# First full version of a fused conditioned linear plus top-1 expert FFN: on-chip routing, fp16 hi/lo weight splitting, and a two-deep gather/compute/scatter pipeline over 23 slot tiles in raw Bass

A Trainium2 kernel in raw Bass, reviewed for correctness before it was run.

## The reference

~~~python
import numpy as np
import jax
import jax.numpy as jnp
def _softmax(x, axis=-1):
    return jax.nn.softmax(x, axis=axis)
def _gelu(x):
    return jax.nn.gelu(x, approximate=True)
def _silu(x):
    return jax.nn.silu(x)
def _sigmoid(x):
    return jax.nn.sigmoid(x)
def _layernorm(x, axis=-1, eps=1e-05):
    m = jnp.mean(x, axis=axis, keepdims=True)
    v = jnp.var(x, axis=axis, keepdims=True)
    return (x - m) / jnp.sqrt(v + eps)
def _scatter_add(tgt, idx, src, axis=0):
    return tgt.at[idx].add(src)
def _segment_sum(src, seg, n):
    return jax.ops.segment_sum(src, seg, n)
kernel_name = 'mk_adaln_ffn_d1_seqx_r4_291817'
def setup_inputs(seed: int=0):
    np.random.seed(seed)
    _w = jnp.asarray
    def _rec_inputs():
        import jax
        import jax.numpy as jnp
        _rk = jax.random.key(seed)
        x = 7.22e-05 + 1 * jax.random.normal(jax.random.fold_in(_rk, 1), (2, 1024, 256), jnp.float32)
        _lenS = 1024 - jax.random.randint(jax.random.fold_in(_rk, 7), (2,), 0, max(1, 1024 // 4) + 1, jnp.int32)
        _lenS2 = 1024 - jax.random.randint(jax.random.fold_in(_rk, 8), (2,), 0, max(1, 1024 // 4) + 1, jnp.int32)
        cond_8 = jax.random.uniform(jax.random.fold_in(_rk, 11), (2, 8), jnp.float32, 0.0, 0.999837)
        return (x, cond_8)
    x, cond_8 = _rec_inputs()
    def _L0_cond_setup():
        import jax, jax.numpy as jnp
        import numpy as np
        key = jax.random.key(seed)
        k1, k2, k3, k4, k5 = jax.random.split(key, 5)
        B, N, T, O, G = (32, 64, 256, 256, 8)
        x = jax.random.normal(k1, (B, N, T), dtype=jnp.float32)
        y = jax.random.uniform(k2, (B, G), dtype=jnp.float32)
        weight = jax.random.normal(k3, (G, O, T), dtype=jnp.float32) * (1.0 / np.sqrt(T))
        mask = jax.random.uniform(k4, (O, T), dtype=jnp.float32)
        bias = jax.random.normal(k5, (O,), dtype=jnp.float32)
        return {'x': x, 'y': y, 'weight': weight, 'mask': mask, 'bias': bias}
    _L0_cond_all = _L0_cond_setup()
    _L0_cond_in = {k: v for k, v in _L0_cond_all.items() if k in ('weight', 'mask', 'bias')}
    del _L0_cond_all
    def _L0_ffn_setup():
        import jax, jax.numpy as jnp
        import numpy as np
        B, S, D, H, E = (4, 512, 256, 1024, 8)
        key = jax.random.key(seed)
        ks = jax.random.split(key, 8)
        s_d = 1.0 / np.sqrt(D)
        s_h = 1.0 / np.sqrt(H)
        return {'x': jax.random.normal(ks[0], (B, S, D), dtype=jnp.float32), 'gate_w': jax.random.uniform(ks[1], (E, D), jnp.float32, -s_d, s_d), 'gate_b': jax.random.uniform(ks[2], (E,), jnp.float32, -s_d, s_d), 'w1': jax.random.uniform(ks[3], (E, H, D), jnp.float32, -s_d, s_d), 'b1': jax.random.uniform(ks[4], (E, H), jnp.float32, -s_d, s_d), 'w2': jax.random.uniform(ks[5], (E, D, H), jnp.float32, -s_h, s_h), 'b2': jax.random.uniform(ks[6], (E, D), jnp.float32, -s_h, s_h)}
    _L0_ffn_all = _L0_ffn_setup()
    _L0_ffn_in = {k: v for k, v in _L0_ffn_all.items() if k in ('gate_w', 'gate_b', 'w1', 'b1', 'w2', 'b2')}
    del _L0_ffn_all
    return {'x': x, 'cond_8': cond_8, 'L0_cond_weight': _L0_cond_in['weight'], 'L0_cond_mask': _L0_cond_in['mask'], 'L0_cond_bias': _L0_cond_in['bias'], 'L0_ffn_gate_w': _L0_ffn_in['gate_w'], 'L0_ffn_gate_b': _L0_ffn_in['gate_b'], 'L0_ffn_w1': _L0_ffn_in['w1'], 'L0_ffn_b1': _L0_ffn_in['b1'], 'L0_ffn_w2': _L0_ffn_in['w2'], 'L0_ffn_b2': _L0_ffn_in['b2']}
def reference(x, cond_8, L0_cond_weight, L0_cond_mask, L0_cond_bias, L0_ffn_gate_w, L0_ffn_gate_b, L0_ffn_w1, L0_ffn_b1, L0_ffn_w2, L0_ffn_b2):
    import jax
    import jax.numpy as jnp
    def _L0_cond_ref(x, y, weight, mask, bias):
        import jax, jax.numpy as jnp
        import numpy as np
        masked_w = weight * mask[None, :, :]
        w_bot = jnp.einsum('bg,got->bot', y, masked_w)
        return jnp.einsum('bnt,bot->bno', x, w_bot) + bias
    def _L0_ffn_ref(x, gate_w, gate_b, w1, b1, w2, b2):
        import jax, jax.numpy as jnp
        import numpy as np
        B, S, D, H, E = (4, 512, 256, 1024, 8)
        b, s, d = x.shape
        xf = x.reshape(-1, d)
        logits = xf @ gate_w.T + gate_b
        top1 = jnp.argmax(logits, axis=-1)
        out = jnp.zeros_like(xf)
        n_experts = w1.shape[0]
        for e in range(n_experts):
            h = jax.nn.relu(xf @ w1[e].T + b1[e])
            y = h @ w2[e].T + b2[e]
            out = out + jnp.where((top1 == e)[:, None], y, jnp.zeros((), y.dtype))
        return out.reshape(b, s, d)
    x = x + _L0_ffn_ref(_L0_cond_ref(x, cond_8, L0_cond_weight, L0_cond_mask, L0_cond_bias), L0_ffn_gate_w, L0_ffn_gate_b, L0_ffn_w1, L0_ffn_b1, L0_ffn_w2, L0_ffn_b2)
    return x
_drawn_inputs = setup_inputs
def setup_inputs(seed=0):
    import zlib
    import numpy as np
    out = dict(_drawn_inputs(seed))
    spreads = {}
    factors = {'L0_ffn_b1': 4.216, 'L0_ffn_b2': 3.278}
    for name, (base, spread) in spreads.items():
        noise = np.random.default_rng([zlib.crc32(name.encode()), seed]).standard_normal(out[name].shape)
        drawn = base * np.exp(spread * noise) if base else spread * noise
        out[name] = jnp.asarray(drawn.astype(out[name].dtype))
    for name, factor in factors.items():
        out[name] = (out[name] * factor).astype(out[name].dtype)
    return out
~~~

## The kernel

A first version; none has passed the check yet.

The kernel forms the two per-batch conditioned weights, folds the gate into the same matmul, and computes features and logits for 2048 tokens in one pass. It then sorts tokens by expert on chip into 23 padded tiles of 128 slots, so each tile runs only its own expert. Weights and activations are split into fp16 high and low halves, and three fp16 products replace one fp32 product. Four engines run a hand-synchronised software pipeline with gather, transpose, layer 1, layer 2, residual and scatter, most of its buffers double.

~~~python
from contextlib import ExitStack
import concourse.bass as bass
from concourse import mybir
ALU = mybir.AluOpType
ACT = mybir.ActivationFunctionType
AX = mybir.AxisListType
F32 = mybir.dt.float32
F16 = mybir.dt.float16
BF16 = mybir.dt.bfloat16
I32 = mybir.dt.int32
P = 128
B, S, D = 2, 1024, 256
E, H, G = 8, 1024, 8
TOK = B * S
TT = TOK // P
TPB = S // P
KD = D // P
KH = H // P
SLOT_TILES = TOK // P + E - 1
ST = SLOT_TILES + 1
RW = D + E
WE = 2 * D * H // P
W1E = D * H // P
CW = KD * D
WSCALE = 64.0
RAW_RING = 2
def build(nc, x_t, x_rows, cond_y, cond_w, cond_mask, cond_bias, gate_t, gate_b, w_all, b1_t, b2, out):
    xf_rows = nc.dram_tensor("xf_rows", [TOK, D], F32, kind="Internal").ap()
    with ExitStack() as ctx:
        def sb(name, shape, dt=F32):
            return ctx.enter_context(nc.sbuf_tensor(name, shape, dt))
        def sem(name):
            return ctx.enter_context(nc.semaphore(name))
        wsplit = sb("wsplit", [P, E, 2, WE], F16)
        shared = sb("shared", [P, RAW_RING * WE])
        rows = sb("rows", [P, TT * RW])
        early = sb("early", [P, 2 * CW + 2 * KD * RW + CW])
        xT = wsplit[:, E - 2, :, :].rearrange("p a n -> p (a n)").bitcast(F32).rearrange("p (k n) -> p k n", k=KD)
        condw = wsplit[:, E - 1, :, :].rearrange("p a n -> p (a n)").bitcast(F32).rearrange("p (g n) -> p g n", g=G)
        raw = shared[:, :].rearrange("p (r n) -> p r n", r=RAW_RING)
        w1s = shared[:, 0:2 * W1E].bitcast(F16).rearrange("p (b a n) -> p b a n", b=2, a=2)
        act_f = shared[:, 2 * W1E:2 * W1E + KH * P]
        hT = shared[:, 2 * W1E + KH * P:2 * W1E + 3 * KH * P].bitcast(F16).rearrange(
            "p (b a n) -> p b a n", b=2, a=2)
        xfl = rows[:, :].rearrange("p (t n) -> p t n", n=RW)
        diag = rows[:, 0:G * P].rearrange("p (g n) -> p g n", g=G)
        b2_all = rows[:, 0:E * D].rearrange("p (e n) -> p e n", e=E)
        wbot = early[:, 0:2 * CW].rearrange("p (b k n) -> p b k n", b=B, k=KD)
        rhs = early[:, 2 * CW:2 * CW + 2 * KD * RW].rearrange("p (b k n) -> p b k n", b=B, k=KD)
        mask = early[:, 2 * CW + 2 * KD * RW:]
        oh_slot = early[:, 0:TT * P // 2].bitcast(BF16).rearrange("p (t n) -> p t n", t=TT)
        y_all = sb("y_all", [P, B * G])
        gate = sb("gate", [P, KD, E])
        bias_col = sb("bias_col", [P, KD])
        bias_mat = sb("bias_mat", [P, KD, P])
        row_bias = sb("row_bias", [P, RW])
        gate_bias = sb("gate_bias", [P, E])
        b1_raw = sb("b1_raw", [P, E, KH])
        b1_s = sb("b1_s", [P, E, KH])
        ident = sb("ident", [P, P])
        ones = sb("ones", [P, P])
        before = sb("before", [P, P], BF16)
        ones_h = sb("ones_h", [P, P], BF16)
        iota_r = sb("iota_r", [P, P], BF16)
        e_less_8 = sb("e_less_8", [P, E])
        tile_no = sb("tile_no", [P, ST])
        tile_at = sb("tile_at", [P, ST])
        tok_tile = sb("tok_tile", [P, TT])
        part_no = sb("part_no", [P, 1])
        best = sb("best", [P, TT])
        pick = sb("pick", [P, TT, E])
        first = sb("first", [P, TT])
        oh = sb("oh", [P, E, TT], BF16)
        count = sb("count", [P, E])
        per_tile = sb("per_tile", [P, E * TT])
        upto = sb("upto", [P, E, TT])
        padded_i = sb("padded_i", [P, 2, E], I32)
        padded = sb("padded", [P, E])
        ends = sb("ends", [P, E])
        offs = sb("offs", [P, 3, E])
        place = sb("place", [P, E, TT])
        slot_f = sb("slot_f", [P, TT])
        slot_i = sb("slot_i", [P, 3, TT], I32)
        slot_lo = sb("slot_lo", [P, TT])
        slot_hi = sb("slot_hi", [P, TT])
        sel = sb("sel", [P, TT, ST])
        tok_rhs = sb("tok_rhs", [P, TT, 2 * ST], BF16)
        tok_f = sb("tok_f", [P, 2 * ST])
        tok_sum = sb("tok_sum", [P, ST])
        tok_of_slot = sb("tok_of_slot", [P, ST], I32)
        past = sb("past", [P, ST, E])
        tile_e = sb("tile_e", [P, ST])
        tile_expert = sb("tile_expert", [P, ST], I32)
        xg = sb("xg", [P, 2, D])
        res = sb("res", [P, 2, D])
        xs = sb("xs", [P, 2, 2, D], F16)
        psum = ctx.enter_context(nc.psum_tensor("psum", [P, 8, 512], F32))
        ps_cond, ps_prefix, ps_xT = psum[:, 0, :], psum[:, 0, 0:E * TT], psum[:, 0, 0:D]
        ps_wT = [psum[:, 1, :], psum[:, 2, :]]
        ps_count, ps_tok = psum[:, 1, 0:E * TT], psum[:, 2, 0:2 * ST]
        ps_gate = psum[:, 3, 0:2 * KD * E + E]
        ps_rows = [psum[:, 4 + n, 0:RW] for n in range(4)]
        ps_h = [[psum[:, 1 + 2 * n + q, :] for q in range(2)] for n in range(2)]
        ps_y = [psum[:, 5 + n, 0:D] for n in range(2)]
        ld_y, ld_mask, ld_small, ld_b1, ld_b2 = map(sem, ["ld_y", "ld_mask", "ld_small", "ld_b1", "ld_b2"])
        ld_cw = [sem(f"ld_cw{n}") for n in range(4)]
        ld_x = [sem(f"ld_x{n}") for n in range(B)]
        ld_raw = [sem(f"ld_raw{e}") for e in range(E)]
        consts = sem("consts")
        pool_step = sem("pool_step")
        diag_ready = sem("diag_ready")
        cond_acc = sem("cond_acc")
        cond_ps = sem("cond_ps")
        wbot_ready = sem("wbot_ready")
        wT_ps = sem("wT_ps")
        wT_ready = sem("wT_ready")
        bias_ready = sem("bias_ready")
        gate_ps = sem("gate_ps")
        rhs_ready = sem("rhs_ready")
        rows_ps = sem("rows_ps")
        rows_ready = sem("rows_ready")
        rows_stored = sem("rows_stored")
        hi_ready = sem("hi_ready")
        split_ready = sem("split_ready")
        oh_ready = sem("oh_ready")
        rank_ps = sem("rank_ps")
        dve_step = sem("dve_step")
        tok_rhs_ready = sem("tok_rhs_ready")
        tok_ps = sem("tok_ps")
        routed = sem("routed")
        x_in = [sem(f"x_in{n}") for n in range(2)]
        res_in = [sem(f"res_in{n}") for n in range(2)]
        res_ready = sem("res_ready")
        xT_ps = sem("xT_ps")
        xhi_ready = sem("xhi_ready")
        xlo_ready = sem("xlo_ready")
        w1_ready = sem("w1_ready")
        h_ps = sem("h_ps")
        h_sum = sem("h_sum")
        hhi_ready = sem("hhi_ready")
        hlo_ready = sem("hlo_ready")
        y_ps = sem("y_ps")
        y_ready = sem("y_ready")
        stored = [sem(f"stored{n}") for n in range(2)]
        N_CONST = 9
        block = ctx.enter_context(nc.Block())
        @block.sync
        def _(sp):
            sp.dma_start(y_all[:, :], cond_y.partition_broadcast(P)).then_inc(ld_y, 16)
            for n in range(4):
                sp.dma_start(condw[:, 2 * n:2 * n + 2, :], cond_w[n]).then_inc(ld_cw[n], 16)
                if n == 0:
                    sp.dma_start(mask, cond_mask).then_inc(ld_mask, 16)
            for b in range(B):
                sp.dma_start(xT[:, :, b * S:(b + 1) * S], x_t[:, :, b * S:(b + 1) * S]).then_inc(ld_x[b], 16)
            for e in range(E):
                if e >= RAW_RING:
                    sp.wait_ge(split_ready, e - RAW_RING + 1)
                sp.dma_start(raw[:, e % RAW_RING, :], w_all[e]).then_inc(ld_raw[e], 16)
            sp.wait_ge(routed, 1)
            sp.wait_ge(rows_stored, 64)
            sp.dma_start(b2_all, b2.partition_broadcast(P)).then_inc(ld_b2, 16)
        @block.gpsimd
        def _(pool):
            g = nc.gpsimd
            g.memset(ident[:, :], 0.0).then_inc(pool_step, 1)
            g.memset(ones[:, :], 1.0).then_inc(consts, 1)
            g.memset(ones_h[:, :], 1.0).then_inc(pool_step, 1)
            pool.wait_ge(pool_step, 2)
            g.affine_select(out=ident[:, :], in_=ident[:, :], compare_op=ALU.not_equal, fill=1.0, base=0,
                            pattern=[[-1, P]], channel_multiplier=1).then_inc(consts, 1)
            g.affine_select(out=before[:, :], in_=ones_h[:, :], compare_op=ALU.is_gt, fill=0.0, base=0,
                            pattern=[[1, P]], channel_multiplier=-1).then_inc(consts, 1)
            def iota(t, pattern, base=0, cm=0):
                g.iota(t, pattern, base=base, channel_multiplier=cm,
                       allow_small_or_imprecise_dtypes=True).then_inc(consts, 1)
            iota(iota_r[:, :], [[1, P]])
            iota(e_less_8[:, :], [[1, E]], base=-E)
            iota(tile_no[:, :], [[1, ST]])
            iota(tile_at[:, :], [[P, ST]])
            iota(tok_tile[:, :], [[1, TT]], base=-TT)
            iota(part_no[:, :], [[0, 1]], cm=1)
            g.memset(xg[:, :, :], 0.0).then_inc(pool_step, 1)
            g.memset(res[:, :, :], 0.0).then_inc(pool_step, 1)
            for n in range(4):
                pool.wait_ge(rows_ready, 4 * n + 4)
                pool.dma_start(xf_rows[4 * n * P:(4 * n + 4) * P, :].rearrange("(t p) d -> p t d", p=P),
                               xfl[:, 4 * n:4 * n + 4, 0:D]).then_inc(rows_stored, 16)
            def gather_x(i):
                if i >= 2:
                    pool.wait_ge(xT_ps, i - 1)
                g.indirect_dma_start(xg[:, i % 2, :], None, xf_rows,
                                     bass.IndirectOffsetOnAxis(ap=tok_of_slot[:, i:i + 1], axis=0),
                                     bounds_check=TOK - 1, oob_is_err=False).then_inc(x_in[i % 2], 16)
            def gather_res(i):
                if i >= 2:
                    pool.wait_ge(stored[i % 2], 16 * (i // 2))
                g.indirect_dma_start(res[:, i % 2, :], None, x_rows,
                                     bass.IndirectOffsetOnAxis(ap=tok_of_slot[:, i:i + 1], axis=0),
                                     bounds_check=TOK - 1, oob_is_err=False).then_inc(res_in[i % 2], 16)
            def add_b2(i):
                e = pool.value_load(tile_expert[0:1, i:i + 1], min_val=0, max_val=E - 1)
                pool.wait_ge(res_in[i % 2], 16 * (i // 2 + 1))
                g.tensor_tensor(res[:, i % 2, :], res[:, i % 2, :],
                                b2_all[:, bass.ds(e, 1), :].rearrange("p a n -> p (a n)"), ALU.add).then_inc(res_ready, 1)
            def scatter(i):
                pool.wait_ge(y_ready, i + 1)
                g.indirect_dma_start(out, bass.IndirectOffsetOnAxis(ap=tok_of_slot[:, i:i + 1], axis=0),
                                     res[:, i % 2, :], None,
                                     bounds_check=TOK - 1, oob_is_err=False).then_inc(stored[i % 2], 16)
            pool.wait_ge(pool_step, 4)
            pool.wait_ge(rows_stored, 64)
            pool.wait_ge(routed, 1)
            gather_x(0)
            gather_x(1)
            gather_res(0)
            pool.wait_ge(ld_b2, 16)
            add_b2(0)
            for i in range(SLOT_TILES):
                if i + 2 < SLOT_TILES:
                    gather_x(i + 2)
                if i + 1 < SLOT_TILES:
                    gather_res(i + 1)
                    add_b2(i + 1)
                scatter(i)
            for n in range(2):
                pool.wait_ge(stored[n], 16 * ((SLOT_TILES - n + 1) // 2))
        @block.scalar
        def _(act):
            a = nc.scalar
            act.dma_start(gate[:, :, :], gate_t).then_inc(ld_small, 16)
            act.dma_start(bias_col[:, :], cond_bias.rearrange("(k p) -> p k", p=P),
                          allow_slow_non_contiguous=True).then_inc(ld_small, 16)
            act.dma_start(row_bias[:, 0:D], cond_bias.partition_broadcast(P)).then_inc(ld_small, 16)
            act.dma_start(gate_bias[:, :], gate_b.partition_broadcast(P)).then_inc(ld_small, 16)
            act.dma_start(b1_raw[:, :, :], b1_t).then_inc(ld_b1, 16)
            act.wait_ge(consts, 2)
            act.wait_ge(ld_y, 16)
            for n in range(G):
                a.mul(diag[:, n, :], ident[:, :], y_all[:, G + n:G + n + 1]).then_inc(diag_ready, 1)
            act.wait_ge(ld_b1, 16)
            a.mul(b1_s[:, :, :], b1_raw[:, :, :], WSCALE).then_inc(bias_ready, 1)
            for b in range(B):
                act.wait_ge(wT_ps, b + 1)
                a.copy(rhs[:, b, :, 0:D], ps_wT[b].rearrange("p (k n) -> p k n", k=KD)).then_inc(wT_ready, 1)
            def weights_hi(e):
                act.wait_ge(ld_raw[e], 16)
                for q in range(4):
                    n = WE // 4
                    last = a.mul(wsplit[:, e, 0, q * n:(q + 1) * n], raw[:, e % RAW_RING, q * n:(q + 1) * n], WSCALE)
                last.then_inc(hi_ready, 1)
            for e in range(E):
                if e == E - 2:
                    act.wait_ge(rows_ps, TT)
                weights_hi(e)
            def x_hi(i, b):
                act.wait_ge(xT_ps, i + 1)
                if not isinstance(i, int) or i >= 2:
                    act.wait_ge(h_ps, 2 * i - 2)
                a.copy(xs[:, b, 0, :], ps_xT).then_inc(xhi_ready, 1)
            def h_hi(i, b):
                if not isinstance(i, int) or i >= 2:
                    act.wait_ge(y_ps, i - 1)
                for q in range(2):
                    act.wait_ge(h_sum, 2 * i + q + 1)
                    a.activation(hT[:, b, 0, q * 512:(q + 1) * 512], act_f[:, q * 512:(q + 1) * 512],
                                 ACT.Relu).then_inc(hhi_ready, 1)
            x_hi(0, 0)
            x_hi(1, 1)
            h_hi(0, 0)
            def tile(i, b):
                x_hi(i + 1, 1 - b)
                h_hi(i, b)
            tile(1, 1)
            with act.Fori(1, (SLOT_TILES - 1) // 2) as j:
                tile(2 * j, 0)
                tile(2 * j + 1, 1)
            h_hi(SLOT_TILES - 1, (SLOT_TILES - 1) % 2)
        @block.vector
        def _(dve):
            v = nc.vector
            step = [0]
            def then(ins):
                ins.then_inc(dve_step, 1)
                step[0] += 1
                dve.wait_ge(dve_step, step[0])
            dve.wait_ge(ld_y, 16)
            acc = wbot[:, 0, :, :].rearrange("p k n -> p (k n)")
            for n in range(G):
                if n % 2 == 0:
                    dve.wait_ge(ld_cw[n // 2], 16)
                if n == 0:
                    then(v.tensor_scalar(acc, condw[:, 0, :], y_all[:, 0:1], None, ALU.mult))
                else:
                    then(v.scalar_tensor_tensor(acc, condw[:, n, :], y_all[:, n:n + 1], acc, ALU.mult, ALU.add))
            dve.wait_ge(ld_mask, 16)
            v.tensor_tensor(acc, acc, mask, ALU.mult).then_inc(wbot_ready, 1)
            dve.wait_ge(cond_ps, 1)
            v.tensor_tensor(wbot[:, 1, :, :].rearrange("p k n -> p (k n)"), ps_cond, mask, ALU.mult).then_inc(wbot_ready, 1)
            dve.wait_ge(ld_small, 64)
            dve.wait_ge(consts, 1)
            for k in range(KD):
                last = v.tensor_scalar(bias_mat[:, k, :], ones[:, :], bias_col[:, k:k + 1], None, ALU.mult)
            last.then_inc(bias_ready, 1)
            dve.wait_ge(gate_ps, 1)
            v.tensor_copy(rhs[:, :, :, D:RW], ps_gate[:, 0:2 * KD * E].rearrange("p (b k e) -> p b k e", b=B, k=KD)).then_inc(rhs_ready, 1)
            then(v.tensor_tensor(row_bias[:, D:RW], ps_gate[:, 2 * KD * E:], gate_bias[:, :], ALU.add))
            def weights_lo(e):
                dve.wait_ge(hi_ready, e + 1)
                for q in range(4):
                    n = WE // 4
                    last = v.scalar_tensor_tensor(wsplit[:, e, 1, q * n:(q + 1) * n],
                                                  raw[:, e % RAW_RING, q * n:(q + 1) * n], WSCALE,
                                                  wsplit[:, e, 0, q * n:(q + 1) * n], ALU.mult, ALU.subtract)
                last.then_inc(split_ready, 1)
            for t in range(TT):
                dve.wait_ge(rows_ps, t + 1)
                v.tensor_tensor(xfl[:, t, :], ps_rows[t % 4], row_bias[:, :], ALU.add).then_inc(rows_ready, 1)
                if t == 7:
                    weights_lo(0)
            logits = xfl[:, :, D:RW]
            def over_e(t):
                return t.unsqueeze(2).to_broadcast([P, TT, E])
            e_bc = e_less_8[:, :].unsqueeze(1).to_broadcast([P, TT, E])
            dve.wait_ge(rows_ready, TT)
            dve.wait_ge(consts, N_CONST)
            then(v.tensor_reduce(best[:, :], logits, AX.X, ALU.max))
            then(v.tensor_tensor(pick[:, :, :], logits, over_e(best[:, :]), ALU.is_equal))
            then(v.tensor_tensor(pick[:, :, :], pick[:, :, :], e_bc, ALU.mult))
            then(v.tensor_reduce(first[:, :], pick[:, :, :], AX.X, ALU.min))
            v.tensor_tensor(oh[:, :, :].rearrange("p e t -> p t e"), e_bc, over_e(first[:, :]),
                            ALU.is_equal).then_inc(oh_ready, 1)
            dve.wait_ge(rank_ps, 1)
            then(v.tensor_copy(per_tile[:, :], ps_count))
            v.tensor_reduce(count[:, :], per_tile[:, :].rearrange("p (e t) -> p e t", e=E), AX.X, ALU.add)
            upto_f = upto[:, :, :].rearrange("p e t -> p (e t)")
            then(v.tensor_tensor_scan(upto_f, ones[:, 0:E * TT], per_tile[:, :], 0.0, ALU.mult, ALU.add))
            then(v.tensor_scalar(padded_i[:, 0, :], count[:, :], float(P - 1), None, ALU.add))
            then(v.tensor_scalar(padded_i[:, 1, :], padded_i[:, 0, :], -P, None, ALU.bitwise_and))
            then(v.tensor_copy(padded[:, :], padded_i[:, 1, :]))
            v.tensor_tensor(offs[:, 1, :], upto[:, :, TT - 1], count[:, :], ALU.subtract)
            then(v.tensor_tensor_scan(ends[:, :], ones[:, 0:E], padded[:, :], 0.0, ALU.mult, ALU.add))
            then(v.tensor_tensor(offs[:, 0, :], ends[:, :], padded[:, :], ALU.subtract))
            then(v.tensor_tensor(offs[:, 2, :], offs[:, 0, :], offs[:, 1, :], ALU.subtract))
            place_f = place[:, :, :].rearrange("p e t -> p (e t)")
            then(v.tensor_tensor(place_f, upto_f, per_tile[:, :], ALU.subtract))
            then(v.tensor_tensor(place_f, ps_prefix, place_f, ALU.add))
            then(v.tensor_tensor(place[:, :, :], place[:, :, :], offs[:, 2, :].unsqueeze(2).to_broadcast([P, E, TT]), ALU.add))
            then(v.tensor_tensor(place[:, :, :], place[:, :, :], oh[:, :, :], ALU.mult))
            then(v.tensor_reduce(slot_f[:, :], place[:, :, :].rearrange("p e t -> p t e"), AX.X, ALU.add))
            then(v.tensor_copy(slot_i[:, 0, :], slot_f[:, :]))
            v.tensor_scalar(slot_i[:, 1, :], slot_i[:, 0, :], P - 1, None, ALU.bitwise_and)
            then(v.tensor_scalar(slot_i[:, 2, :], slot_i[:, 0, :], 7, None, ALU.logical_shift_right))
            v.tensor_copy(slot_lo[:, :], slot_i[:, 1, :])
            then(v.tensor_copy(slot_hi[:, :], slot_i[:, 2, :]))
            then(v.tensor_tensor(sel[:, :, :], tile_no[:, :].unsqueeze(1).to_broadcast([P, TT, ST]),
                                 slot_hi[:, :].unsqueeze(2).to_broadcast([P, TT, ST]), ALU.is_equal))
            v.tensor_scalar(tok_rhs[:, :, 0:ST], sel[:, :, :], part_no[:, 0:1], None, ALU.mult)
            v.tensor_tensor(tok_rhs[:, :, ST:2 * ST], sel[:, :, :],
                            tok_tile[:, :].unsqueeze(2).to_broadcast([P, TT, ST]), ALU.mult).then_inc(tok_rhs_ready, 1)
            for t in range(TT):
                v.tensor_scalar(oh_slot[:, t, :], iota_r[:, :], slot_lo[:, t:t + 1], None, ALU.is_equal).then_inc(tok_rhs_ready, 1)
            then(v.tensor_tensor(past[:, :, :], ends[:, :].unsqueeze(1).to_broadcast([P, ST, E]),
                                 tile_at[:, :].unsqueeze(2).to_broadcast([P, ST, E]), ALU.is_le))
            then(v.tensor_reduce(tile_e[:, :], past[:, :, :], AX.X, ALU.add))
            v.tensor_scalar(tile_expert[:, :], tile_e[:, :], float(E - 1), None, ALU.min)
            dve.wait_ge(tok_ps, 1)
            then(v.tensor_copy(tok_f[:, :], ps_tok))
            then(v.scalar_tensor_tensor(tok_sum[:, :], tok_f[:, ST:2 * ST], float(P), tok_f[:, 0:ST], ALU.mult, ALU.add))
            v.tensor_scalar(tok_of_slot[:, :], tok_sum[:, :], float(TOK), None, ALU.add).then_inc(routed, 1)
            for e in range(1, E):
                weights_lo(e)
            dve.wait_ge(split_ready, E)
            dve.wait_ge(routed, 1)
            dve.wait_ge(bias_ready, 2)
            def expert(i):
                return dve.value_load(tile_expert[0:1, bass.ds(i, 1)], min_val=0, max_val=E - 1)
            def w1_copy(i, b):
                e = expert(i)
                if not isinstance(i, int) or i >= 2:
                    dve.wait_ge(h_ps, 2 * i - 2)
                v.tensor_copy(w1s[:, b, :, :], wsplit[:, bass.ds(e, 1), :, 0:W1E].rearrange("p o a n -> p (o a) n")).then_inc(w1_ready, 1)
            def x_lo(i, b):
                dve.wait_ge(xhi_ready, i + 1)
                v.tensor_tensor(xs[:, b, 1, :], ps_xT, xs[:, b, 0, :], ALU.subtract).then_inc(xlo_ready, 1)
            def add_b1(i, b):
                e = expert(i)
                for q in range(2):
                    dve.wait_ge(h_ps, 2 * i + q + 1)
                    if not isinstance(i, int) or i >= 1:
                        dve.wait_ge(hhi_ready, 2 * i + q - 1)
                        dve.wait_ge(hlo_ready, 2 * i + q - 1)
                    bias = b1_s[:, bass.ds(e, 1), q * 4:q * 4 + 4].rearrange("p o k -> p (o k)").unsqueeze(2).to_broadcast([P, 4, P])
                    v.tensor_tensor(act_f[:, q * 512:(q + 1) * 512].rearrange("p (k n) -> p k n", k=4),
                                    ps_h[b][q].rearrange("p (k n) -> p k n", k=4), bias, ALU.add).then_inc(h_sum, 1)
            def h_lo(i, b):
                for q in range(2):
                    dve.wait_ge(hhi_ready, 2 * i + q + 1)
                    v.scalar_tensor_tensor(hT[:, b, 1, q * 512:(q + 1) * 512], act_f[:, q * 512:(q + 1) * 512], 0.0,
                                           hT[:, b, 0, q * 512:(q + 1) * 512], ALU.max, ALU.subtract).then_inc(hlo_ready, 1)
            def y_out(i, b):
                dve.wait_ge(y_ps, i + 1)
                dve.wait_ge(res_ready, i + 1)
                v.scalar_tensor_tensor(res[:, b, :], ps_y[b], 1.0 / (WSCALE * WSCALE), res[:, b, :],
                                       ALU.mult, ALU.add).then_inc(y_ready, 1)
            w1_copy(0, 0)
            x_lo(0, 0)
            def tile(i, b, first=False, last=False):
                if not last:
                    w1_copy(i + 1, 1 - b)
                add_b1(i, b)
                if not last:
                    x_lo(i + 1, 1 - b)
                h_lo(i, b)
                if not first:
                    y_out(i - 1, 1 - b)
            tile(0, 0, first=True)
            tile(1, 1)
            with dve.Fori(1, (SLOT_TILES - 1) // 2) as j:
                tile(2 * j, 0)
                tile(2 * j + 1, 1)
            tile(SLOT_TILES - 1, (SLOT_TILES - 1) % 2, last=True)
            y_out(SLOT_TILES - 1, (SLOT_TILES - 1) % 2)
        @block.tensor
        def _(pe):
            t_ = nc.tensor
            for n in range(G):
                pe.wait_ge(diag_ready, n + 1)
                if n % 2 == 0:
                    pe.wait_ge(ld_cw[n // 2], 16)
                last = t_.matmul(ps_cond, diag[:, n, :], condw[:, n, :], start=(n == 0), stop=(n == G - 1))
            last.then_inc(cond_ps, 1)
            pe.wait_ge(ld_small, 64)
            pe.wait_ge(bias_ready, 2)
            for b in range(B):
                pe.wait_ge(wbot_ready, b + 1)
                for kt in range(KD):
                    for ko in range(KD):
                        last = t_.transpose(ps_wT[b][:, kt * D + ko * P:kt * D + ko * P + P],
                                            wbot[:, b, ko, kt * P:kt * P + P], ident[:, :])
                last.then_inc(wT_ps, 1)
            for b in range(B):
                for kt in range(KD):
                    at = (b * KD + kt) * E
                    for ko in range(KD):
                        t_.matmul(ps_gate[:, at:at + E], wbot[:, b, ko, kt * P:kt * P + P], gate[:, ko, :],
                                  start=(ko == 0), stop=(ko == KD - 1))
            for ko in range(KD):
                last = t_.matmul(ps_gate[:, 2 * KD * E:], bias_mat[:, ko, :], gate[:, ko, :],
                                 start=(ko == 0), stop=(ko == KD - 1))
            last.then_inc(gate_ps, 1)
            pe.wait_ge(rhs_ready, 1)
            for t in range(TT):
                b = t // TPB
                if t % TPB == 0:
                    pe.wait_ge(ld_x[b], 16)
                    pe.wait_ge(wT_ready, b + 1)
                if t >= 4:
                    pe.wait_ge(rows_ready, t - 3)
                for k in range(KD):
                    last = t_.matmul(ps_rows[t % 4], xT[:, k, t * P:(t + 1) * P], rhs[:, b, k, :],
                                     start=(k == 0), stop=(k == KD - 1))
                last.then_inc(rows_ps, 1)
            pe.wait_ge(oh_ready, 1)
            oh_f = oh[:, :, :].rearrange("p e t -> p (e t)")
            t_.matmul(ps_prefix, before[:, :], oh_f, start=True, stop=True)
            t_.matmul(ps_count, ones_h[:, :], oh_f, start=True, stop=True).then_inc(rank_ps, 1)
            for t in range(TT):
                pe.wait_ge(tok_rhs_ready, t + 2)
                last = t_.matmul(ps_tok, oh_slot[:, t, :], tok_rhs[:, t, :], start=(t == 0), stop=(t == TT - 1))
            last.then_inc(tok_ps, 1)
            pe.wait_ge(routed, 1)
            def transpose_x(i, b, turn):
                pe.wait_ge(x_in[b], 16 * turn)
                if not isinstance(i, int) or i >= 1:
                    pe.wait_ge(xlo_ready, i)
                for k in range(KD):
                    last = t_.transpose(ps_xT[:, k * P:(k + 1) * P], xg[:, b, k * P:(k + 1) * P], ident[:, :])
                last.then_inc(xT_ps, 1)
            def layer1(i, b):
                pe.wait_ge(w1_ready, i + 1)
                pe.wait_ge(xlo_ready, i + 1)
                if not isinstance(i, int) or i >= 2:
                    pe.wait_ge(h_sum, 2 * i - 2)
                for c in range(KH):
                    o = ps_h[b][c // 4][:, (c % 4) * P:(c % 4 + 1) * P]
                    for k in range(KD):
                        for wp, xp in ((0, 0), (0, 1), (1, 0)):
                            last = t_.matmul(o, w1s[:, b, wp, k * H + c * P:k * H + (c + 1) * P],
                                             xs[:, b, xp, k * P:(k + 1) * P],
                                             start=(k + wp + xp == 0), stop=(k == KD - 1 and wp == 1))
                    if c % 4 == 3:
                        last.then_inc(h_ps, 1)
            def layer2(i, b):
                e = pe.value_load(tile_expert[0:1, bass.ds(i, 1)], min_val=0, max_val=E - 1)
                pe.wait_ge(hlo_ready, 2 * i + 2)
                if not isinstance(i, int) or i >= 2:
                    pe.wait_ge(y_ready, i - 1)
                for c in range(KH):
                    for hp, wp in ((0, 0), (0, 1), (1, 0)):
                        last = t_.matmul(ps_y[b], hT[:, b, hp, c * P:(c + 1) * P],
                                         wsplit[:, bass.ds(e, 1), wp, W1E + c * D:W1E + (c + 1) * D].rearrange("p o n -> p (o n)"),
                                         start=(c + hp + wp == 0), stop=(c == KH - 1 and hp == 1))
                last.then_inc(y_ps, 1)
            transpose_x(0, 0, 1)
            layer1(0, 0)
            transpose_x(1, 1, 1)
            layer1(1, 1)
            transpose_x(2, 0, 2)
            layer2(0, 0)
            with pe.Fori(1, (SLOT_TILES - 1) // 2) as j:
                layer1(2 * j, 0)
                transpose_x(2 * j + 1, 1, j + 1)
                layer2(2 * j - 1, 1)
                layer1(2 * j + 1, 1)
                transpose_x(2 * j + 2, 0, j + 2)
                layer2(2 * j, 0)
            n = SLOT_TILES - 1
            layer1(n, n % 2)
            layer2(n - 1, 1 - n % 2)
            layer2(n, n % 2)
def kernel(x, cond_8, L0_cond_weight, L0_cond_mask, L0_cond_bias, L0_ffn_gate_w, L0_ffn_gate_b,
           L0_ffn_w1, L0_ffn_b1, L0_ffn_w2, L0_ffn_b2):
    import numpy as np
    import concourse.bacc as bacc
    from concourse.bass_utils import run_bass_kernel_spmd
    def c(a):
        return np.ascontiguousarray(a)
    x, y, cw, cm, cb, gw, gb, w1, b1, w2, b2 = map(np.asarray, (
        x, cond_8, L0_cond_weight, L0_cond_mask, L0_cond_bias, L0_ffn_gate_w, L0_ffn_gate_b,
        L0_ffn_w1, L0_ffn_b1, L0_ffn_w2, L0_ffn_b2))
    rows = x.reshape(TOK, D)
    w1_l = w1.transpose(0, 2, 1).reshape(E, KD, P, H).transpose(0, 2, 1, 3).reshape(E, P, W1E)
    w2_l = w2.transpose(0, 2, 1).reshape(E, KH, P, D).transpose(0, 2, 1, 3).reshape(E, P, W1E)
    arrays = {
        "x_t": c(rows.T.reshape(KD, P, TOK).transpose(1, 0, 2)),
        "x_rows": c(rows),
        "cond_y": c(y.reshape(B * G)),
        "cond_w": c(cw.reshape(4, 2, KD, P, D).transpose(0, 3, 1, 2, 4).reshape(4, P, 2, CW)),
        "cond_mask": c(cm.reshape(KD, P, D).transpose(1, 0, 2).reshape(P, CW)),
        "cond_bias": c(cb),
        "gate_t": c(gw.T.reshape(KD, P, E).transpose(1, 0, 2)),
        "gate_b": c(gb),
        "w_all": c(np.concatenate([w1_l, w2_l], axis=2)),
        "b1_t": c(b1.reshape(E, KH, P).transpose(2, 0, 1)),
        "b2": c(b2),
    }
    nc = bacc.Bacc("TRN2", target_bir_lowering=False, num_devices=1)
    args = [nc.dram_tensor(n, a.shape, mybir.dt.from_np(a.dtype), kind="ExternalInput").ap() for n, a in arrays.items()]
    out = nc.dram_tensor("out", (TOK, D), F32, kind="ExternalOutput").ap()
    build(nc, *args, out)
    r = run_bass_kernel_spmd(nc, [arrays], core_ids=[0])
    return r.results[0]["out"].reshape(B, S, D)
~~~

## The check

The check is the build for the chip, then a run in the instruction-level simulator with its race detector on. The run must end, and the outputs must be finite and agree with the reference within bounds. The ways it can end:

A. it passes
B. a data race: two accesses to the same memory (SBUF, PSUM or DRAM) that nothing orders, a PSUM bank conflict among them
C. a semaphore race: a wait that different increments can meet, or an increment or clear that is not ordered with a wait and can change what the wait sees
D. deadlock or hang: instructions wait on each other for ever, whether the build finds the cycle, the simulator stops, or the run times out
E. NaN or inf turns up in an output or on the way
F. wrong values: finite, but they differ from the reference by more than the check allows
G. a read of memory that was never written or still holds another tile's data, or an access out of bounds
H. the build refuses the kernel: no space, an operand or instruction that the hardware rules do not allow, or a check of the builder such as low-precision accumulation
I. the chip stops the program with an error

## The review, before the run

**SBUF aliases**
- `diag`, `xfl` and `b2_all` share `rows`. DVE writes `xfl` after `cond_ps`. The `b2` load waits `routed` and `rows_stored` 64, so both the logits reads and the stores are done.
- `xT` and `condw` live in `wsplit[6]` and `wsplit[7]`. ACT waits `rows_ps, TT` before `weights_hi(6)`. DVE's `condw` reads reach that point through `wbot_ready`.
- `oh_slot` covers `wbot`, whose last PE reader is behind `gate_ps`.
- `w1s`, `act_f` and `hT` cover `raw`. DVE waits `split_ready, E`, and ACT first writes `hT` after `h_sum`.
- The raw ring waits `split_ready` at e-1. `weights_lo(0)` at t == 7 releases e=2 and the rest follow routing, so there is no cycle.

**PSUM**
- Bank 0 passes from `ps_cond` to `ps_prefix` to `ps_xT`. `transpose_x(i)` waits `xlo_ready >= i`, and `x_lo` runs after `xhi_ready`, so PE, ACT and DVE never meet there.
- `ps_h` uses banks 1–4, `ps_y` banks 5–6 and rows banks 4–7. Layer 1 waits `h_sum >= 2i-2` and layer 2 waits `y_ready >= i-1`.
- Several start groups share one bank (`ps_gate`, `ps_wT`, `ps_h`). Each closes before the next opens. The Trainium skill, "PSUM — Partial Sum Buffer", says a start clears bits and not data, so finished groups survive.

**Counts**
- `consts` receives 1+1+1+6 = 9, which equals `N_CONST`.
- `Fori(1, 11)` covers tiles 2..21, with 0, 1 and 22 peeled. PE transposes 0..22, and turn `i//2+1` holds on every trip.
- `h_ps`, `h_sum`, `hhi_ready` and `hlo_ready` each gain 2 per tile. `2i+q-1` is exactly tile i-1, half q.
- Final `stored` waits are 16·12 and 16·11, matching 12 even and 11 odd scatters.
- `gather_x(i)` waits `xT_ps >= i-1`, so no two gathers in flight share a semaphore.

**Deadlock**
- `transpose_x(i+2)` needs `gather_x(i+2)`, which follows `scatter(i-1)`. That needs `layer2(i-1)`, which precedes it in PE order. `y_out(i-1)` comes in DVE tile i before anything that needs it. The chain closes.

**Routing and values**
- The first-index argmax through `e-8` and min is right. The exclusive prefix uses `before[p,j]=1` for p<j.
- Empty slots give 0+2048, beyond `TOK-1`, and are skipped. `xg` and `res` are memset, so skipped rows stay finite.
- Every token has one slot, and slot_hi ≤ 22 is below `ST`, so all of `out` is written.
- The scale 64·64 is undone in `y_out`. bf16 holds 0..127 and -16..-1 exactly. Only a near tie in the logits could flip an expert, which is unlikely at fp32 error.

**Space**
- The large tensors take 191,104 bytes per partition and the rest about 18.5 KB, roughly 209.6 KB. The Trainium skill, "SBUF — State Buffer", gives about 208 KiB (212,992 bytes) usable. It fits with about 3.3 KB left.

**Doubtful places**
- `scatter(21)` against `scatter(22)` on `out`. Every earlier pair is serialised because `gather_res(i+1)` waits for `scatter(i-1)` before `scatter(i)`. In the last trip that call is skipped, so the two may overlap. Their rows are disjoint by construction, so only a detector that takes the whole of `out` would object. This place deserves the least trust.
- Unstepped DVE results such as `count`, `offs[:, 1, :]` and `slot_lo` rely on a later instruction's semaphore implying earlier completion. The strict FIFO queue of VectorE supports that.
- Builder acceptance is not shown by the code: `-P` as a bitwise immediate, merging the size-1 dimension in `b1_s[:, bass.ds(e, 1), ...]`, and register use for the dynamic layer 2 operands.

Chances: A 57%, B 14%, C 4%, D 4%, E 1%, F 6%, G 2%, H 11%, I 1%.
Forecast: A.

## The result

The version passed the check.

## Why

The version passed. No earlier try and no run with a part left out is shown, so the reasons below come from counting in the code.

**Routing.** Padding each expert to 128 slots needs at most 16 + 7 = 23 tiles, which is `SLOT_TILES`. An empty slot sums to 0 and becomes 2048 through `float(TOK)`. That lies past `bounds_check=TOK - 1`, so the gathers and the scatter skip it. Without the `tok_tile` base of `-TT` and the matching `float(TOK)`, an empty slot would decode to row 0, a real row. The memsets of `xg` and `res`, awaited by `pool.wait_ge(pool_step, 4)`, keep skipped rows from being unwritten memory.

**Shared SBUF.** `oh_slot` takes `TT * P // 2` = 1024 words of `early`, exactly `2 * CW`, so it ends where `rhs` begins. `w1s`, `act_f` and `hT` end at word 7168 of the 8192 in `shared`. DVE reuses them after `dve.wait_ge(split_ready, E)`. Each `weights_lo` waits for `hi_ready`, so ACT's reads of `raw` are finished too. `act.wait_ge(rows_ps, TT)` keeps `weights_hi(6)` off `xT`.

**Single buffers in the tile loop.** `act_f` has one copy. `add_b1(i)` waits for `hhi_ready` and `hlo_ready` at `2 * i + q - 1`, which is tile i-1, half q. The `hhi_ready` wait repeats a count that `h_lo(i-1)` has already waited for earlier in the DVE stream. `ps_xT` is also single: `transpose_x(i)` waits `xlo_ready` at i. `x_lo` follows `xhi_ready`, so both readers are done.

**Double buffers.** `layer1(i)` waits `h_sum >= 2i-2`, `w1_copy` and `x_hi` wait `h_ps >= 2i-2`, and `h_hi` waits `y_ps >= i-1`. Each names tile i-2, the last user of that half. Tiles 0 and 1 skip these waits, since no earlier tile used their halves. The same expressions hold in the peeled tile 22 and in `Fori(1, 11)`, which covers tiles 2 to 21 in the ACT and DVE streams. PE peels and groups its steps differently but calls each of its three functions once per tile.

**Gathers.** `gather_x(i)` waits `xT_ps` at i-1, so the earlier gather on that `x_in` semaphore has been consumed. The turns `j + 1` and `j + 2` equal `i // 2 + 1` for tiles 2j+1 and 2j+2.

**Progress.** The transpose of tile i+2 needs a gather issued after `scatter(i-1)`. That scatter needs `y_out(i-1)` in DVE tile i, while `x_lo(i+2)` comes only in DVE tile i+1. `layer2(i-1)` also stands before that transpose in PE order. Delaying `y_out` by one tile, still after `x_lo`, would have closed a cycle.

**Numbers.** Layer 1 carries a factor 64, `b1_s` carries the same 64, and layer 2 brings it to 4096. `y_out` divides by `WSCALE * WSCALE` before adding the unscaled residual and `b2`.

**Scatters.** For i from 1 to 21, `gather_res(i+1)` waits for `scatter(i-1)` before `scatter(i)` is issued. The last trip skips that call, so `scatter(22)` has no wait on `scatter(21)`. Their in-range rows are disjoint.

**Not settled.** The pass does not show whether those two scatters overlapped in time or whether the detector separated them by row. Nor does it show how close the nearest logits came to a tie, or how much of the error bound was used. No run on other seeds is shown.

## On a chip

A chip run is still open on whether the fp32 matmul rounding there leaves every argmax as in the reference, and on the skipping of out-of-range indirect rows; nothing shown settles either. The safety of an overlap of the last two scatters rests on the code alone, which makes their rows disjoint.

## The review in hindsight

The review was right. What decided it was working each wait back to a tile: "`2i+q-1` is exactly tile i-1, half q", and likewise `2i-2`, `i-1` and `i//2+1`, across the loop and the peeled tiles. It paired that with the order of the scatter, gather and transpose chain, which closed the deadlock question.

It also found a place where a protecting wait falls away, `scatter(21)` against `scatter(22)`, and weighed it by whether the rows can coincide.

One real gap is that it checked `consts` only as a total of nine. ACT relies on a prefix, `act.wait_ge(consts, 2)`, to mean that `ident` is complete. This holds because the Pool stream raises `consts` first for `ones` and second for the `ident` select, with the `before` select third. Issuing the `before` select ahead of the `ident` select would have let ACT read an unfinished `ident`, with the total still nine. A total would not have shown that; the order of the increments does.

## What to carry to other kernels

In a hand-synchronised pipeline, turn every wait value into the tile and half it names, then check it against the last user of that buffer in the loop body, the peeled head and the peeled tail. Look separately at waits that come as a side effect of another call, because the last trip may skip the call. Where several instructions raise one semaphore, check the prefix that each waiter relies on, and that the increments must arrive in that order, as well as the total.
